# Separate DMA completion semaphores for the adjacency cuts, the x loads and the output stores in the two-layer graph kernel

A Trainium2 kernel in raw Bass, reviewed for correctness before it was run.

## The reference

~~~python
import numpy as np
import jax
import jax.numpy as jnp
def _softmax(x, axis=-1):
    return jax.nn.softmax(x, axis=axis)
def _gelu(x):
    return jax.nn.gelu(x, approximate=True)
def _silu(x):
    return jax.nn.silu(x)
def _sigmoid(x):
    return jax.nn.sigmoid(x)
def _layernorm(x, axis=-1, eps=1e-05):
    m = jnp.mean(x, axis=axis, keepdims=True)
    v = jnp.var(x, axis=axis, keepdims=True)
    return (x - m) / jnp.sqrt(v + eps)
def _scatter_add(tgt, idx, src, axis=0):
    return tgt.at[idx].add(src)
def _segment_sum(src, seg, n):
    return jax.ops.segment_sum(src, seg, n)
kernel_name = 'mk_adj_preln_d2_adj_r2_0f9d6b'
def setup_inputs(seed: int=0):
    np.random.seed(seed)
    _w = jnp.asarray
    def _rec_inputs():
        import jax
        import jax.numpy as jnp
        _gk = jax.random.key(seed)
        x = -0.0003929 + 0.9999 * jax.random.normal(jax.random.fold_in(_gk, 1), (8, 1024, 256), jnp.float32)
        _w = (1.0 + jnp.arange(1024, dtype=jnp.float32)) ** (-0.5)
        _w = _w / _w.mean()
        _pij = jnp.clip(0.00195312 * _w[:, None] * _w[None, :], 0.0, 1.0)
        _a = jax.random.uniform(jax.random.fold_in(_gk, 2), (1024, 1024)) < _pij
        _a = jnp.logical_or(_a, jnp.swapaxes(_a, -1, -2))
        _a = jnp.logical_or(_a, jnp.eye(1024, dtype=bool))
        _af = _a.astype(jnp.float32)
        _af = _af * jax.random.uniform(jax.random.fold_in(_gk, 3), (1024, 1024), jnp.float32, 0.05, 1)
        adj = _af
        return (x, adj)
    x, adj = _rec_inputs()
    def _L0_gnn_setup():
        import jax, jax.numpy as jnp
        import numpy as np
        B, N, F_IN, F_OUT = (16, 1024, 256, 256)
        key = jax.random.key(seed)
        k1, k2, k3 = jax.random.split(key, 3)
        x = jax.random.normal(k1, (B, N, F_IN), dtype=jnp.float32)
        adj = jax.random.uniform(k2, (N, N), dtype=jnp.float32)
        bound = np.sqrt(6.0 / F_OUT)
        weight = jax.random.uniform(k3, (F_IN, F_OUT), dtype=jnp.float32, minval=-bound, maxval=bound)
        bias = jnp.zeros((F_OUT,), dtype=jnp.float32)
        return {'x': x, 'adj': adj, 'weight': weight, 'bias': bias}
    _L0_gnn_all = _L0_gnn_setup()
    _L0_gnn_in = {k: v for k, v in _L0_gnn_all.items() if k in ('weight', 'bias')}
    del _L0_gnn_all
    def _L1_gnn_setup():
        import jax, jax.numpy as jnp
        import numpy as np
        ALPHA = 0.2
        key = jax.random.key(seed)
        k0, k1, k2, k3 = jax.random.split(key, 4)
        B, N, C, F = (64, 512, 256, 256)
        x = jax.random.normal(k0, (B, N, C), dtype=jnp.float32)
        W = jax.random.normal(k1, (C, F), dtype=jnp.float32) * (1.414 / np.sqrt(C + F))
        a = jax.random.normal(k2, (2 * F, 1), dtype=jnp.float32) * (1.414 / np.sqrt(2 * F + 1))
        beta = jnp.ones((1,), dtype=jnp.float32)
        mask = (jax.random.uniform(k3, (N, N)) < 0.3).astype(jnp.float32)
        return {'x': x, 'W': W, 'a': a, 'beta': beta, 'mask': mask}
    _L1_gnn_all = _L1_gnn_setup()
    _L1_gnn_in = {k: v for k, v in _L1_gnn_all.items() if k in ('W', 'a', 'beta')}
    del _L1_gnn_all
    return {'x': x, 'adj': adj, 'L0_gnn_weight': _L0_gnn_in['weight'], 'L0_gnn_bias': _L0_gnn_in['bias'], 'L1_gnn_W': _L1_gnn_in['W'], 'L1_gnn_a': _L1_gnn_in['a'], 'L1_gnn_beta': _L1_gnn_in['beta']}
def reference(x, adj, L0_gnn_weight, L0_gnn_bias, L1_gnn_W, L1_gnn_a, L1_gnn_beta):
    import jax
    import jax.numpy as jnp
    def _L0_gnn_ref(x, adj, weight, bias):
        import jax, jax.numpy as jnp
        import numpy as np
        B, N, F_IN, F_OUT = (16, 1024, 256, 256)
        deg = adj.sum(axis=1)
        deg_inv_sqrt = jnp.where(deg > 0, jax.lax.rsqrt(deg), 0.0)
        norm_adj = adj * deg_inv_sqrt[:, None] * deg_inv_sqrt[None, :]
        support = jnp.einsum('bni,io->bno', x, weight)
        output = jnp.einsum('nm,bmo->bno', norm_adj, support)
        return output + bias
    def _L1_gnn_ref(x, W, a, beta, mask):
        import jax, jax.numpy as jnp
        import numpy as np
        ALPHA = 0.2
        F_ = W.shape[1]
        h = jnp.einsum('bnc,cf->bnf', x, W)
        a1, a2 = (a[:F_, 0], a[F_:, 0])
        s1 = jnp.einsum('bnf,f->bn', h, a1)
        s2 = jnp.einsum('bnf,f->bn', h, a2)
        e = jax.nn.leaky_relu(s1[:, :, None] + s2[:, None, :], negative_slope=ALPHA)
        e = e * mask[None, :, :]
        att = jax.nn.softmax(e, axis=2)
        h_prime = jnp.einsum('bij,bjf->bif', att, h)
        return jax.nn.elu(h_prime + beta * h)
    h = jnp.maximum(_layernorm(x, axis=-1), 0.0)
    x = x + _L0_gnn_ref(h, adj, L0_gnn_weight, L0_gnn_bias)
    h = jnp.maximum(_layernorm(x, axis=-1), 0.0)
    x = x + _L1_gnn_ref(h, L1_gnn_W, L1_gnn_a, L1_gnn_beta, adj)
    return x
_drawn_inputs = setup_inputs
def setup_inputs(seed=0):
    import zlib
    import numpy as np
    out = dict(_drawn_inputs(seed))
    spreads = {'L0_gnn_bias': (0.0, 0.1)}
    factors = {'L1_gnn_a': 8.0}
    for name, (base, spread) in spreads.items():
        noise = np.random.default_rng([zlib.crc32(name.encode()), seed]).standard_normal(out[name].shape)
        drawn = base * np.exp(spread * noise) if base else spread * noise
        out[name] = jnp.asarray(drawn.astype(out[name].dtype))
    for name, factor in factors.items():
        out[name] = (out[name] * factor).astype(out[name].dtype)
    return out
~~~

## The kernel before

This version failed with a semaphore race:

~~~text
SemaphoreRace: PE (I-1743) waits for semaphore $101 adj_loaded >= 16, which can be met by SP (I-52) (incremented it to 16) and also by SP (I-55) (incremented it to 64): on hardware the wait may pass after either.
~~~

~~~python
from contextlib import ExitStack
import concourse.bass as bass
from concourse import mybir
ALU = mybir.AluOpType
ACT = mybir.ActivationFunctionType
AX = mybir.AxisListType
F32 = mybir.dt.float32
F16 = mybir.dt.float16
P = 128
B, N, C = 8, 1024, 256
NT = N // P
CT = C // P
HALF = 512
NK = N // HALF
TK = HALF // P
GROUPS = NK * CT
EPS = 1e-5
SLOPE = 0.2
ADJ_SCALE = 8.0
W_SCALE = 16.0
LOWEST = -3.0e38
RING = 4
ELU_RING = 2
PAIRS = 3
def two_layers(nc, x, adj, w0, bias, w1, a, beta, out):
    with ExitStack() as ctx:
        def sb(name, shape, dt):
            return ctx.enter_context(nc.sbuf_tensor(name, shape, dt))
        def sem(name):
            return ctx.enter_context(nc.semaphore(name))
        adj_rows = sb("adj_rows", [P, NT, N], F32)
        adjT_hi = sb("adjT_hi", [P, NT, N], F16)
        adjT_lo = sb("adjT_lo", [P, NT, N], F16)
        xin = sb("xin", [P, 2, NT, C], F32)
        xmid = sb("xmid", [P, 2, NT, C], F32)
        h_f32 = sb("h_f32", [P, NT, C], F32)
        h1_hi = sb("h1_hi", [P, NT, C], F16)
        h1_lo = sb("h1_lo", [P, NT, C], F16)
        h2_hi = sb("h2_hi", [P, 2, NT, C], F16)
        h2_lo = sb("h2_lo", [P, 2, NT, C], F16)
        u_hi = sb("u_hi", [P, CT, HALF], F16)
        u_lo = sb("u_lo", [P, CT, HALF], F16)
        v_hi = sb("v_hi", [P, CT, HALF], F16)
        v_lo = sb("v_lo", [P, CT, HALF], F16)
        pT_hi = sb("pT_hi", [P, NK, NT, HALF], F16)
        pT_lo = sb("pT_lo", [P, NK, NT, HALF], F16)
        score = sb("score", [P, RING, N], F32)
        s2_rows = sb("s2_rows", [P, N], F32)
        elu_neg = sb("elu_neg", [P, ELU_RING, C], F32)
        elu_pos = sb("elu_pos", [P, ELU_RING, C], F32)
        ident = sb("ident", [P, P], F32)
        ones = sb("ones", [P, P], F32)
        bias_rows = sb("bias_rows", [P, C], F32)
        w0_hi = sb("w0_hi", [P, CT, C], F16)
        w0_lo = sb("w0_lo", [P, CT, C], F16)
        w1_hi = sb("w1_hi", [P, CT, C], F16)
        w1_lo = sb("w1_lo", [P, CT, C], F16)
        wa_rows = sb("wa_rows", [P, 2, C], F32)
        beta_col = sb("beta_col", [P, 1], F32)
        a_cols = sb("a_cols", [P, 2 * CT], F32)
        neg_half = sb("neg_half", [P, NT], F32)
        deg = sb("deg", [P, NT], F32)
        deg_pos = sb("deg_pos", [P, NT], F32)
        dinv = sb("dinv", [P, NT], F32)
        dinv_out = sb("dinv_out", [P, NT], F32)
        st1 = sb("st1", [P, NT, 6], F32)
        mv1 = sb("mv1", [P, NT, 2], F32)
        ve1 = sb("ve1", [P, NT], F32)
        rs1 = sb("rs1", [P, NT], F32)
        sc1 = sb("sc1", [P, NT], F32)
        mr1 = sb("mr1", [P, NT], F32)
        sh1 = sb("sh1", [P, NT], F32)
        st2 = sb("st2", [P, NT, 6], F32)
        mv2 = sb("mv2", [P, NT, 2], F32)
        ve2 = sb("ve2", [P, NT], F32)
        sc2 = sb("sc2", [P, NT], F32)
        mr2 = sb("mr2", [P, NT], F32)
        sh2 = sb("sh2", [P, NT], F32)
        s1_col = sb("s1_col", [P, 2, NT], F32)
        s1_col4 = sb("s1_col4", [P, 2, NT], F32)
        s2_col = sb("s2_col", [P, NT], F32)
        dots_out = sb("dots_out", [P, C], F32)
        max5 = sb("max5", [P, NT], F32)
        neg_max = sb("neg_max", [P, NT], F32)
        row_sum = sb("row_sum", [P, 2, NT], F32)
        beta_sum = sb("beta_sum", [P, NT], F32)
        sum_scaled = sb("sum_scaled", [P, NT], F32)
        inv_sum = sb("inv_sum", [P, 2, NT], F32)
        w0_raw = score[:, 0, 0:CT * C].rearrange("p (k c) -> p k c", k=CT)
        w1_raw = score[:, 0, CT * C:2 * CT * C].rearrange("p (k c) -> p k c", k=CT)
        w1T = score[:, 1, 0:CT * C].rearrange("p (k c) -> p k c", k=CT)
        a_wide = score[:, 1, CT * C:CT * C + 4 * P].rearrange("p (k c) -> p k c", k=2 * CT)
        mix_ps = ctx.enter_context(nc.psum_tensor("mix_ps", [P, 2, HALF], F32))
        proj_ps = ctx.enter_context(nc.psum_tensor("proj_ps", [P, TK, C], F32))
        tr_ps = ctx.enter_context(nc.psum_tensor("tr_ps", [P, 2, N], F32))
        small_loaded, adj_loaded, x_loaded, out_stored = map(sem, ("small_loaded", "adj_loaded", "x_loaded", "out_stored"))
        consts = sem("consts")
        wide_made, wT_tr, wT_made, wa_done, wa_made = map(sem, ("wide_made", "wT_tr", "wT_made", "wa_done", "wa_made"))
        w_split, w_scaled, deg_made, dinv_made = map(sem, ("w_split", "w_scaled", "deg_made", "dinv_made"))
        adjT_tr, adjT_hi_made, adjT_lo_made = map(sem, ("adjT_tr", "adjT_hi_made", "adjT_lo_made"))
        bn1, stats1, norm1_step, norm1, h1_made, h1_hi_made, h1_split, biased = map(
            sem, ("bn1", "stats1", "norm1_step", "norm1", "h1_made", "h1_hi_made", "h1_split", "biased"))
        u_done, u_hi_made, u_split, p0_done, x1_made = map(sem, ("u_done", "u_hi_made", "u_split", "p0_done", "x1_made"))
        bn2, stats2, norm2_step, norm2, h2_made, h2_hi_made, h2_split = map(
            sem, ("bn2", "stats2", "norm2_step", "norm2", "h2_made", "h2_hi_made", "h2_split"))
        dots, dots4, s2_diag, s2_done, s2_made = map(sem, ("dots", "dots4", "s2_diag", "s2_done", "s2_made"))
        relu_made, leaky, masked, neg_max_made, exp_made, beta_made, p_made = map(
            sem, ("relu_made", "leaky", "masked", "neg_max_made", "exp_made", "beta_made", "p_made"))
        p_tr, pT_hi_made, pT_split = map(sem, ("p_tr", "pT_hi_made", "pT_split"))
        v_done, v_hi_made, v_split, p1_done = map(sem, ("v_done", "v_hi_made", "v_split", "p1_done"))
        scaled, inv_made = map(sem, ("scaled", "inv_made"))
        elu_exp, elu_relu, elu_low, elu_sum, out_made = map(sem, ("elu_exp", "elu_relu", "elu_low", "elu_sum", "out_made"))
        adj_cols = adj.rearrange("(t p) m -> p t m", p=P)
        x_rows = x.rearrange("b (t p) c -> b p t c", p=P)
        out_rows = out.rearrange("b (t p) c -> b p t c", p=P)
        ADJ_CUTS = 4
        CUT = N // ADJ_CUTS
        def wait(eng, semaphore, value):
            if not isinstance(value, int) or value > 0:
                eng.wait_ge(semaphore, value)
        passed = sem("passed")
        def wait_first(eng, semaphore, value):
            if not isinstance(value, int):
                eng.wait_ge(semaphore, value)
                eng.sem_inc(passed, 1)
            elif value > 0:
                eng.wait_ge(semaphore, value)
        def of(rows, batch):
            if isinstance(batch, int):
                return rows[batch]
            return rows[bass.ds(batch, 1)].rearrange("o p t c -> p (o t) c")
        def iterations(eng, run):
            run(-1, -1)
            run(0, 0)
            with eng.Fori(0, PAIRS) as q:
                run(q * 2 + 1, 1)
                run(q * 2 + 2, 2)
            run(B - 1, B - 1)
            run(B, B)
        def has_prev(s): return s >= 1
        def has_attn(s): return 0 <= s < B
        def has_next(s): return s < B - 1
        block = ctx.enter_context(nc.Block())
        @block.sync
        def _(sp):
            for cut in range(ADJ_CUTS):
                sp.dma_start(adj_rows[:, :, cut * CUT:(cut + 1) * CUT],
                             adj_cols[:, :, cut * CUT:(cut + 1) * CUT]).then_inc(adj_loaded, 16)
            def load(b, s):
                wait(sp, x1_made, NT * (b - 1))
                sp.dma_start(xin[:, s % 2], of(x_rows, b)).then_inc(x_loaded, 16)
            def store(b, s):
                for k in range(NK):
                    sp.wait_ge(out_made, ELU_RING + NT * b + TK * (k + 1))
                    sp.dma_start(of(out_rows, b)[:, k * TK:(k + 1) * TK],
                                 xmid[:, s % 2, k * TK:(k + 1) * TK]).then_inc(out_stored, 16)
            load(0, 0)
            load(1, 1)
            load(2, 2)
            with sp.Fori(0, 2) as q:
                for c in range(2):
                    load(q * 2 + c + 3, c + 3)
                    store(q * 2 + c, c)
            load(7, 7)
            for b in range(4, B):
                store(b, b)
            sp.wait_ge(out_stored, 16 * NK * B)
        @block.gpsimd
        def _(pool):
            pool.memset(elu_neg[:], 0.0).then_inc(out_made, ELU_RING)
            pool.memset(ident[:], 0.0).then_inc(consts, 1)
            pool.memset(ones[:], 1.0).then_inc(consts, 1)
            pool.memset(neg_half[:], -0.5).then_inc(consts, 1)
            pool.wait_ge(consts, 3)
            pool.affine_select(out=ident[:], in_=ident[:], compare_op=ALU.not_equal, fill=1.0, base=0,
                               pattern=[[-1, P]], channel_multiplier=1).then_inc(consts, 1)
            pool.wait_ge(deg_made, NT)
            pool.tensor_scalar(deg_pos[:], deg[:], 0.0, None, ALU.is_gt).then_inc(dinv_made, 1)
            pool.tensor_scalar(dinv_out[:], deg[:], 1.2e-38, None, ALU.max).then_inc(dinv_made, 1)
            pool.wait_ge(dinv_made, 2)
            pool.tensor_tensor(dinv[:], dinv_out[:], neg_half[:], ALU.pow).then_inc(dinv_made, 1)
            pool.wait_ge(dinv_made, 3)
            pool.tensor_tensor(dinv[:], dinv[:], deg_pos[:], ALU.mult).then_inc(dinv_made, 1)
            pool.wait_ge(dinv_made, 4)
            pool.tensor_scalar(dinv_out[:], dinv[:], 1.0 / (ADJ_SCALE * W_SCALE), None, ALU.mult).then_inc(dinv_made, 1)
            def norm_1(bb, k):
                t = slice(k * TK, (k + 1) * TK)
                n = 4 * (NK * bb + k)
                wait_first(pool, stats1, NT * bb + TK * (k + 1))
                pool.tensor_scalar(ve1[:, t], mv1[:, t, 1], EPS, None, ALU.add).then_inc(norm1_step, 1)
                pool.wait_ge(norm1_step, n + 1)
                pool.tensor_tensor(rs1[:, t], ve1[:, t], neg_half[:, t], ALU.pow).then_inc(norm1_step, 1)
                pool.wait_ge(norm1_step, n + 2)
                pool.tensor_tensor(sc1[:, t], rs1[:, t], dinv[:, t], ALU.mult).then_inc(norm1_step, 1)
                pool.wait_ge(norm1_step, n + 3)
                pool.tensor_tensor(mr1[:, t], mv1[:, t, 0], sc1[:, t], ALU.mult).then_inc(norm1_step, 1)
                wait_first(pool, norm1_step, n + 4)
                pool.tensor_scalar(sh1[:, t], mr1[:, t], -1.0, None, ALU.mult).then_inc(norm1, 1)
            def norm_2(bb, k):
                t = slice(k * TK, (k + 1) * TK)
                n = 3 * (NK * bb + k)
                wait_first(pool, stats2, NT * bb + TK * (k + 1))
                pool.tensor_scalar(ve2[:, t], mv2[:, t, 1], EPS, None, ALU.add).then_inc(norm2_step, 1)
                pool.wait_ge(norm2_step, n + 1)
                pool.tensor_tensor(sc2[:, t], ve2[:, t], neg_half[:, t], ALU.pow).then_inc(norm2_step, 1)
                pool.wait_ge(norm2_step, n + 2)
                pool.tensor_tensor(mr2[:, t], mv2[:, t, 0], sc2[:, t], ALU.mult).then_inc(norm2_step, 1)
                wait_first(pool, norm2_step, n + 3)
                pool.tensor_scalar(sh2[:, t], mr2[:, t], -1.0, None, ALU.mult).then_inc(norm2, 1)
            def split_1(bb, k):
                for t in range(k * TK, (k + 1) * TK):
                    if t == 0:
                        wait(pool, u_done, GROUPS * bb)
                    wait_first(pool, h1_made, NT * bb + t + 1)
                    pool.tensor_copy(h1_hi[:, t], h_f32[:, t]).then_inc(h1_hi_made, 1)
                    pool.wait_ge(h1_hi_made, NT * bb + t + 1)
                    pool.tensor_tensor(h1_lo[:, t], h_f32[:, t], h1_hi[:, t], ALU.subtract).then_inc(h1_split, 1)
            def split_2(bb, s, k):
                for t in range(k * TK, (k + 1) * TK):
                    if t == 0:
                        wait(pool, v_done, GROUPS * (bb - 1))
                    wait_first(pool, h2_made, NT * bb + t + 1)
                    pool.tensor_copy(h2_hi[:, s % 2, t], h_f32[:, t]).then_inc(h2_hi_made, 1)
                    pool.wait_ge(h2_hi_made, NT * bb + t + 1)
                    pool.tensor_tensor(h2_lo[:, s % 2, t], h_f32[:, t], h2_hi[:, s % 2, t], ALU.subtract).then_inc(h2_split, 1)
            def add_bias(bb, s):
                for t in range(NT):
                    pool.wait_ge(h1_made, NT * bb + t + 1)
                    pool.tensor_tensor(xin[:, s % 2, t], xin[:, s % 2, t], bias_rows[:], ALU.add).then_inc(biased, 1)
            def output(bb, s, k):
                for t in range(k * TK, (k + 1) * TK):
                    pool.wait_ge(elu_low, NT * bb + t + 1)
                    pool.tensor_tensor(xmid[:, s % 2, t], xmid[:, s % 2, t], elu_neg[:, t % ELU_RING], ALU.add).then_inc(elu_sum, 1)
                    pool.wait_ge(elu_sum, NT * bb + t + 1)
                    pool.tensor_tensor(xmid[:, s % 2, t], xmid[:, s % 2, t], elu_pos[:, t % ELU_RING], ALU.add).then_inc(out_made, 1)
            def run(b, s):
                if has_next(s):
                    norm_1(b + 1, 0)
                    norm_1(b + 1, 1)
                if has_prev(s):
                    output(b - 1, s - 1, 0)
                if has_next(s):
                    split_1(b + 1, 0)
                    split_1(b + 1, 1)
                    add_bias(b + 1, s + 1)
                if has_prev(s):
                    output(b - 1, s - 1, 1)
                if has_next(s):
                    norm_2(b + 1, 0)
                    split_2(b + 1, s + 1, 0)
                    norm_2(b + 1, 1)
                    split_2(b + 1, s + 1, 1)
            pool.wait_ge(dinv_made, 5)
            pool.wait_ge(small_loaded, 16 * 5)
            iterations(pool, run)
        @block.scalar
        def _(act):
            act.dma_start(w0_raw, w0.rearrange("(k p) c -> p k c", p=P)).then_inc(small_loaded, 16)
            act.dma_start(w1_raw, w1.rearrange("(k p) c -> p k c", p=P)).then_inc(small_loaded, 16)
            act.dma_start(a_cols[:], a.rearrange("(k p) o -> p (k o)", p=P), allow_slow_non_contiguous=True).then_inc(small_loaded, 16)
            act.dma_start(bias_rows[:], bias.rearrange("(o c) -> o c", o=1).broadcast_to([P, C])).then_inc(small_loaded, 16)
            act.dma_start(beta_col[:], beta.rearrange("(o c) -> o c", o=1).broadcast_to([P, 1])).then_inc(small_loaded, 16)
            act.wait_ge(small_loaded, 16 * 5)
            act.activation(w0_hi[:], w0_raw, ACT.Copy, scale=W_SCALE).then_inc(w_scaled, 1)
            act.activation(w1_hi[:], w1_raw, ACT.Copy, scale=W_SCALE).then_inc(w_scaled, 1)
            for m in range(NT):
                act.wait_ge(adjT_tr, m + 1)
                act.activation(adjT_hi[:, m], tr_ps[:, m % 2], ACT.Copy, scale=ADJ_SCALE).then_inc(adjT_hi_made, 1)
            def norm_relu_1(bb, s, k):
                act.wait_ge(norm1, NK * bb + k + 1)
                for t in range(k * TK, (k + 1) * TK):
                    act.activation(h_f32[:, t], xin[:, s % 2, t], ACT.Relu, bias=sh1[:, t:t + 1],
                                   scale=sc1[:, t:t + 1]).then_inc(h1_made, 1)
            def norm_relu_2(bb, s, k):
                act.wait_ge(norm2, NK * bb + k + 1)
                for t in range(k * TK, (k + 1) * TK):
                    act.wait_ge(h1_split, NT * bb + t + 1)
                    act.activation(h_f32[:, t], xmid[:, s % 2, t], ACT.Relu, bias=sh2[:, t:t + 1],
                                   scale=sc2[:, t:t + 1]).then_inc(h2_made, 1)
            def keep_s2(b, s):
                wait(act, leaky, NT * b)
                act.wait_ge(s2_done, b + 1)
                act.activation(s2_rows[:], tr_ps[:, s % 2], ACT.Copy).then_inc(s2_made, 1)
            def relu(b, s, t):
                if t == 0:
                    act.wait_ge(dots4, NK * b + NK)
                    act.wait_ge(s2_made, b + 1)
                wait(act, p_tr, NT * b + t + 1 - RING)
                act.activation(score[:, t % RING], s2_rows[:], ACT.Relu, bias=s1_col4[:, s % 2, t:t + 1],
                               scale=4.0).then_inc(relu_made, 1)
            def exp(b, s, t):
                act.wait_ge(neg_max_made, NT * b + t + 1)
                act.activation(score[:, t % RING], score[:, t % RING], ACT.Exp, bias=neg_max[:, t:t + 1],
                               scale=SLOPE, accum_out=row_sum[:, s % 2, t:t + 1]).then_inc(exp_made, 1)
            def hi_pT(b, s, t):
                k = t // TK
                if t % TK == 0:
                    wait(act, v_done, GROUPS * (b - 1) + CT * (k + 1))
                act.wait_ge(p_tr, NT * b + t + 1)
                act.activation(pT_hi[:, k, :, (t % TK) * P:(t % TK + 1) * P],
                               tr_ps[:, (s + t + 1) % 2].rearrange("p (j i) -> p j i", j=NT),
                               ACT.Copy).then_inc(pT_hi_made, 1)
            def hi_u(bb, g):
                wait(act, p0_done, NT * bb + TK * (g // CT))
                act.wait_ge(u_done, GROUPS * bb + g + 1)
                act.activation(u_hi[:, g % CT], mix_ps[:, g % 2], ACT.Copy).then_inc(u_hi_made, 1)
            def hi_v(bb, g):
                wait(act, p1_done, NT * bb + TK * (g // CT))
                act.wait_ge(v_done, GROUPS * bb + g + 1)
                act.activation(v_hi[:, g % CT], mix_ps[:, g % 2], ACT.Copy).then_inc(v_hi_made, 1)
            def elu(bb, s, k):
                act.wait_ge(inv_made, NK * bb + k + 1)
                for t in range(k * TK, (k + 1) * TK):
                    act.wait_ge(out_made, ELU_RING + NT * bb + t + 1 - ELU_RING)
                    act.wait_ge(p1_done, NT * bb + t + 1)
                    inv = inv_sum[:, s % 2, t:t + 1]
                    act.activation(elu_neg[:, t % ELU_RING], proj_ps[:, t % TK], ACT.Exp, scale=inv).then_inc(elu_exp, 1)
                    act.activation(elu_pos[:, t % ELU_RING], proj_ps[:, t % TK], ACT.Relu, scale=inv).then_inc(elu_relu, 1)
            def run(b, s):
                if has_prev(s):
                    elu(b - 1, s - 1, 0)
                if has_attn(s):
                    keep_s2(b, s)
                    relu(b, s, 0)
                    relu(b, s, 1)
                if has_next(s):
                    norm_relu_1(b + 1, s + 1, 0)
                for t in range(NT):
                    if has_attn(s):
                        exp(b, s, t)
                        if t + 2 < NT:
                            relu(b, s, t + 2)
                        if t >= 1:
                            hi_pT(b, s, t - 1)
                    if t == 0 and has_next(s):
                        norm_relu_1(b + 1, s + 1, 1)
                    if t in (0, 1) and has_prev(s):
                        hi_v(b - 1, 2 + t)
                    if t == 3 and has_prev(s):
                        elu(b - 1, s - 1, 1)
                    if t == 5 and has_next(s):
                        norm_relu_2(b + 1, s + 1, 0)
                    if t in (2, 3, 4, 5) and has_next(s):
                        hi_u(b + 1, t - 2)
                    if t in (6, 7) and has_attn(s):
                        hi_v(b, t - 6)
                if has_attn(s):
                    hi_pT(b, s, NT - 1)
                if has_next(s):
                    norm_relu_2(b + 1, s + 1, 1)
            act.wait_ge(dinv_made, 5)
            iterations(act, run)
        @block.tensor
        def _(pe):
            def product(dst, left, right, first, last):
                pe.matmul(dst, left[0], right[0], start=first, stop=False)
                pe.matmul(dst, left[0], right[1], start=False, stop=False)
                return pe.matmul(dst, left[1], right[0], start=False, stop=last)
            pe.wait_ge(consts, 4)
            pe.wait_ge(small_loaded, 16 * 5)
            for k in range(CT):
                for f in range(CT):
                    mm = pe.transpose(proj_ps[:, f, k * P:(k + 1) * P], w1_raw[:, k, f * P:(f + 1) * P], ident[:])
            mm.then_inc(wT_tr, 1)
            pe.wait_ge(wT_made, 1)
            pe.wait_ge(wide_made, 4)
            for i in range(2):
                for f in range(CT):
                    mm = pe.matmul(proj_ps[:, 2 + i], a_wide[:, i * CT + f], w1T[:, f], start=f == 0, stop=f == CT - 1)
            mm.then_inc(wa_done, 1)
            for m in range(NT):
                pe.wait_ge(adj_loaded, 16 * (m * P // CUT + 1))
                if m >= 2:
                    pe.wait_ge(adjT_lo_made, m - 1)
                for n in range(NT):
                    mm = pe.transpose(tr_ps[:, m % 2, n * P:(n + 1) * P], adj_rows[:, n, m * P:(m + 1) * P], ident[:])
                mm.then_inc(adjT_tr, 1)
            def mix_u(bb, g):
                k, c = g // CT, g % CT
                cols = slice(c * P, (c + 1) * P)
                rows = slice(k * HALF, (k + 1) * HALF)
                for m in range(NT):
                    if g == 0:
                        pe.wait_ge(h1_split, NT * bb + m + 1)
                    mm = product(mix_ps[:, g % 2], (h1_hi[:, m, cols], h1_lo[:, m, cols]),
                                 (adjT_hi[:, m, rows], adjT_lo[:, m, rows]), m == 0, m == NT - 1)
                mm.then_inc(u_done, 1)
            def mix_v(bb, s, g):
                k, c = g // CT, g % CT
                cols = slice(c * P, (c + 1) * P)
                pe.wait_ge(pT_split, NT * bb + TK * (k + 1))
                for m in range(NT):
                    if g == 0:
                        pe.wait_ge(h2_split, NT * bb + m + 1)
                    mm = product(mix_ps[:, g % 2], (h2_hi[:, s % 2, m, cols], h2_lo[:, s % 2, m, cols]),
                                 (pT_hi[:, k, m], pT_lo[:, k, m]), m == 0, m == NT - 1)
                mm.then_inc(v_done, 1)
            def project(left_hi, left_lo, w_hi, w_lo, i, done):
                rows = slice(i * P, (i + 1) * P)
                for c in range(CT):
                    mm = product(proj_ps[:, i], (left_hi[:, c, rows], left_lo[:, c, rows]),
                                 (w_hi[:, c], w_lo[:, c]), c == 0, c == CT - 1)
                mm.then_inc(done, 1)
            def project_u(bb, s, k):
                pe.wait_ge(u_split, GROUPS * bb + CT * (k + 1))
                for i in range(TK):
                    if k == 1:
                        pe.wait_ge(x1_made, NT * bb + i + 1)
                    elif s >= 2:
                        pe.wait_ge(elu_relu, NT * (bb - 2) + TK + i + 1)
                    else:
                        wait(pe, x1_made, NT * (bb - 1) + TK + i + 1)
                    project(u_hi, u_lo, w0_hi, w0_lo, i, p0_done)
            def project_v(bb, s, k):
                pe.wait_ge(v_split, GROUPS * bb + CT * (k + 1))
                for i in range(TK):
                    if k == 1:
                        pe.wait_ge(elu_relu, NT * bb + i + 1)
                    elif s < B - 1:
                        pe.wait_ge(x1_made, NT * (bb + 1) + TK + i + 1)
                    else:
                        pe.wait_ge(elu_relu, NT * (bb - 1) + TK + i + 1)
                    project(v_hi, v_lo, w1_hi, w1_lo, i, p1_done)
            def spread_s2(b, s):
                wait(pe, pT_split, NT * b - 1)
                for t in range(NT):
                    pe.wait_ge(s2_diag, NT * b + t + 1)
                    mm = pe.matmul(tr_ps[:, s % 2, t * P:(t + 1) * P], ones[:], h_f32[:, t, 0:P], start=True, stop=True)
                mm.then_inc(s2_done, 1)
            def transpose_p(b, s, t):
                if t == 1:
                    pe.wait_ge(s2_made, b + 1)
                else:
                    wait(pe, pT_split, NT * b + t - 1 if t else NT * b)
                pe.wait_ge(p_made, NT * b + t + 1)
                for j in range(NT):
                    mm = pe.transpose(tr_ps[:, (s + t + 1) % 2, j * P:(j + 1) * P],
                                      score[:, t % RING, j * P:(j + 1) * P], ident[:])
                mm.then_inc(p_tr, 1)
            def run(b, s):
                if has_prev(s):
                    project_v(b - 1, s - 1, 0)
                if has_attn(s):
                    spread_s2(b, s)
                for t in range(NT):
                    if t in (0, 1) and has_prev(s):
                        pe.wait_ge(v_split, GROUPS * (b - 1) + t + 1)
                        mix_v(b - 1, s - 1, 2 + t)
                    if t in (2, 3) and has_next(s):
                        if has_prev(s):
                            pe.wait_ge(v_split, GROUPS * (b - 1) + t + 1)
                        else:
                            wait(pe, u_split, GROUPS * b + t + 1)
                        mix_u(b + 1, t - 2)
                    if t in (4, 5) and has_next(s):
                        pe.wait_ge(u_split, GROUPS * (b + 1) + t - 3)
                        mix_u(b + 1, t - 2)
                    if t in (6, 7) and has_attn(s):
                        if has_next(s):
                            pe.wait_ge(u_split, GROUPS * (b + 1) + t - 3)
                        else:
                            pe.wait_ge(v_split, GROUPS * (b - 1) + t - 3)
                        mix_v(b, s, t - 6)
                    if t == 2 and has_prev(s):
                        project_v(b - 1, s - 1, 1)
                    if t == 4 and has_next(s):
                        project_u(b + 1, s + 1, 0)
                    if t == 6 and has_next(s):
                        project_u(b + 1, s + 1, 1)
                    if has_attn(s):
                        transpose_p(b, s, t)
            pe.wait_ge(adjT_lo_made, NT)
            pe.wait_ge(w_split, 2)
            pe.wait_ge(wa_made, 1)
            iterations(pe, run)
        @block.vector
        def _(dve):
            dve.wait_ge(small_loaded, 16 * 5)
            dve.wait_ge(consts, 4)
            for i in range(2 * CT):
                dve.tensor_scalar(a_wide[:, i], ones[:], a_cols[:, i:i + 1], None, ALU.mult).then_inc(wide_made, 1)
            dve.wait_ge(wT_tr, 1)
            dve.tensor_copy(w1T, proj_ps[:, 0:CT]).then_inc(wT_made, 1)
            dve.wait_ge(w_scaled, 2)
            dve.scalar_tensor_tensor(w0_lo[:], w0_raw, W_SCALE, w0_hi[:], ALU.mult, ALU.subtract).then_inc(w_split, 1)
            dve.scalar_tensor_tensor(w1_lo[:], w1_raw, W_SCALE, w1_hi[:], ALU.mult, ALU.subtract).then_inc(w_split, 1)
            dve.wait_ge(wa_done, 1)
            dve.tensor_copy(wa_rows[:], proj_ps[:, 2:4]).then_inc(wa_made, 1)
            for m in range(NT):
                dve.wait_ge(adjT_hi_made, m + 1)
                dve.scalar_tensor_tensor(adjT_lo[:, m], tr_ps[:, m % 2], ADJ_SCALE, adjT_hi[:, m], ALU.mult,
                                         ALU.subtract).then_inc(adjT_lo_made, 1)
            dve.wait_ge(adj_loaded, 16 * ADJ_CUTS)
            for t in range(NT):
                dve.reduce_sum(deg[:, t:t + 1], adj_rows[:, t], AX.X).then_inc(deg_made, 1)
            def stats_1(bb, s):
                wait(dve, x_loaded, (bb + 1) * 16)
                for t in range(NT):
                    dve.bn_stats(st1[:, t], xin[:, s % 2, t]).then_inc(bn1, 1)
                for t in range(NT):
                    wait_first(dve, bn1, NT * bb + t + 1)
                    dve.bn_aggr(mv1[:, t], st1[:, t]).then_inc(stats1, 1)
            def x1_stats_2(bb, s, k):
                tiles = range(k * TK, (k + 1) * TK)
                wait(dve, out_stored, 16 * (NK * (bb - 2) + k + 1))
                for t in tiles:
                    dve.wait_ge(biased, NT * bb + t + 1)
                    dve.wait_ge(p0_done, NT * bb + t + 1)
                    dve.scalar_tensor_tensor(xmid[:, s % 2, t], proj_ps[:, t % TK], dinv_out[:, t:t + 1],
                                             xin[:, s % 2, t], ALU.mult, ALU.add).then_inc(x1_made, 1)
                for t in tiles:
                    dve.wait_ge(x1_made, NT * bb + t + 1)
                    dve.bn_stats(st2[:, t], xmid[:, s % 2, t]).then_inc(bn2, 1)
                for t in tiles:
                    wait_first(dve, bn2, NT * bb + t + 1)
                    dve.bn_aggr(mv2[:, t], st2[:, t]).then_inc(stats2, 1)
            def dots_2(bb, s, k):
                tiles = range(k * TK, (k + 1) * TK)
                for t in tiles:
                    dve.wait_ge(h2_made, NT * bb + t + 1)
                    dve.tensor_tensor_reduce(dots_out[:], h_f32[:, t], wa_rows[:, 0], 1.0, 0.0, ALU.mult,
                                             ALU.add, s1_col[:, s % 2, t:t + 1]).then_inc(dots, 1)
                    dve.wait_ge(h2_split, NT * bb + t + 1)
                    dve.tensor_tensor_reduce(h_f32[:, t], h_f32[:, t], wa_rows[:, 1], 1.0, 0.0, ALU.mult,
                                             ALU.add, s2_col[:, t:t + 1]).then_inc(dots, 1)
                for t in tiles:
                    dve.wait_ge(dots, 2 * (NT * bb + t + 1))
                    dve.tensor_scalar(h_f32[:, t, 0:P], ident[:], s2_col[:, t:t + 1], None, ALU.mult).then_inc(s2_diag, 1)
                dve.tensor_scalar(s1_col4[:, s % 2, k * TK:(k + 1) * TK], s1_col[:, s % 2, k * TK:(k + 1) * TK],
                                  4.0, None, ALU.mult).then_inc(dots4, 1)
            def score_max(b, s, t):
                dve.wait_ge(relu_made, NT * b + t + 1)
                dve.scalar_tensor_tensor(score[:, t % RING], s2_rows[:], s1_col[:, s % 2, t:t + 1], score[:, t % RING],
                                         ALU.add, ALU.add).then_inc(leaky, 1)
                wait_first(dve, leaky, NT * b + t + 1)
                dve.tensor_tensor_reduce(score[:, t % RING], score[:, t % RING], adj_rows[:, t], 1.0, LOWEST, ALU.mult,
                                         ALU.max, max5[:, t:t + 1]).then_inc(masked, 1)
                dve.wait_ge(masked, NT * b + t + 1)
                dve.tensor_scalar(neg_max[:, t:t + 1], max5[:, t:t + 1], -SLOPE, None, ALU.mult).then_inc(neg_max_made, 1)
            def add_beta(b, s, t):
                dve.wait_ge(exp_made, NT * b + t + 1)
                dve.tensor_scalar(beta_sum[:, t:t + 1], row_sum[:, s % 2, t:t + 1], beta_col[:, 0:1], None,
                                  ALU.mult).then_inc(beta_made, 1)
                dve.wait_ge(beta_made, NT * b + t + 1)
                diag = score[:, t % RING, t * P:(t + 1) * P]
                dve.scalar_tensor_tensor(diag, ident[:], beta_sum[:, t:t + 1], diag, ALU.mult, ALU.add).then_inc(p_made, 1)
            def invert_sums(b, s, k):
                t = slice(k * TK, (k + 1) * TK)
                dve.tensor_scalar(sum_scaled[:, t], row_sum[:, s % 2, t], W_SCALE, None, ALU.mult).then_inc(scaled, 1)
                dve.wait_ge(scaled, NK * b + k + 1)
                dve.reciprocal(inv_sum[:, s % 2, t], sum_scaled[:, t]).then_inc(inv_made, 1)
            def lo_pT(b, s, t):
                k = t // TK
                cols = slice((t % TK) * P, (t % TK + 1) * P)
                dve.wait_ge(pT_hi_made, NT * b + t + 1)
                dve.scalar_tensor_tensor(pT_lo[:, k, :, cols], tr_ps[:, (s + t + 1) % 2].rearrange("p (j i) -> p j i", j=NT),
                                         1.0, pT_hi[:, k, :, cols], ALU.mult, ALU.subtract).then_inc(pT_split, 1)
            def lo_u(bb, g):
                dve.wait_ge(u_hi_made, GROUPS * bb + g + 1)
                dve.scalar_tensor_tensor(u_lo[:, g % CT], mix_ps[:, g % 2], 1.0, u_hi[:, g % CT],
                                         ALU.mult, ALU.subtract).then_inc(u_split, 1)
            def lo_v(bb, g):
                dve.wait_ge(v_hi_made, GROUPS * bb + g + 1)
                dve.scalar_tensor_tensor(v_lo[:, g % CT], mix_ps[:, g % 2], 1.0, v_hi[:, g % CT],
                                         ALU.mult, ALU.subtract).then_inc(v_split, 1)
            def elu_neg_part(bb, k):
                for t in range(k * TK, (k + 1) * TK):
                    dve.wait_ge(elu_relu, NT * bb + t + 1)
                    dve.tensor_scalar(elu_neg[:, t % ELU_RING], elu_neg[:, t % ELU_RING], 1.0, -1.0, ALU.min, ALU.add).then_inc(elu_low, 1)
            def run(b, s):
                if has_next(s):
                    stats_1(b + 1, s + 1)
                if has_prev(s):
                    elu_neg_part(b - 1, 0)
                if has_attn(s):
                    score_max(b, s, 0)
                for t in range(NT):
                    if has_attn(s):
                        if t + 1 < NT:
                            score_max(b, s, t + 1)
                        add_beta(b, s, t)
                        if t >= 1:
                            lo_pT(b, s, t - 1)
                        if t == 4:
                            invert_sums(b, s, 0)
                    if t in (0, 1) and has_prev(s):
                        lo_v(b - 1, 2 + t)
                    if t == 3 and has_prev(s):
                        elu_neg_part(b - 1, 1)
                    if t == 6 and has_next(s):
                        dots_2(b + 1, s + 1, 0)
                    if t in (2, 3, 4, 5) and has_next(s):
                        lo_u(b + 1, t - 2)
                    if t in (6, 7) and has_attn(s):
                        lo_v(b, t - 6)
                    if t == 4 and has_next(s):
                        x1_stats_2(b + 1, s + 1, 0)
                    if t == 6 and has_next(s):
                        x1_stats_2(b + 1, s + 1, 1)
                if has_attn(s):
                    invert_sums(b, s, 1)
                    lo_pT(b, s, NT - 1)
                if has_next(s):
                    dots_2(b + 1, s + 1, 1)
            dve.wait_ge(wa_made, 1)
            dve.wait_ge(dinv_made, 5)
            iterations(dve, run)
_INS = ["x", "adj", "L0_gnn_weight", "L0_gnn_bias", "L1_gnn_W", "L1_gnn_a", "L1_gnn_beta"]
def kernel(**inputs):
    import numpy as np
    import concourse.bacc as bacc
    from concourse.bass_utils import run_bass_kernel_spmd
    nc = bacc.Bacc("TRN2", target_bir_lowering=False, num_devices=1)
    arrays, args = {}, []
    for name in _INS:
        a = np.ascontiguousarray(inputs[name])
        arrays["in_" + name] = a
        args.append(nc.dram_tensor("in_" + name, a.shape, mybir.dt.from_np(a.dtype), kind="ExternalInput").ap())
    args.append(nc.dram_tensor("out_x", inputs["x"].shape, F32, kind="ExternalOutput").ap())
    two_layers(nc, *args)
    r = run_bass_kernel_spmd(nc, [arrays], core_ids=[0])
    return r.results[0]["out_x"]
~~~

## The change

The change gives every adjacency, x or output DMA that may be in flight beside another of its kind its own semaphore. There is one per adjacency column cut, one per parity of the x input buffer, and one per parity and half of the output buffer. The loop index `q` is passed to each engine's `run`, so that the VectorE waits can be stated as per-parity counts, `(q + s // 2) * 16`. A wait on one of these then names exactly one transfer, and the rest of the pipeline keeps its order.

~~~diff
--- before.py
+++ after.py
@@ -20,8 +20,10 @@
 W_SCALE = 16.0
 LOWEST = -3.0e38
 RING = 4
 ELU_RING = 2
+ADJ_CUTS = 4
+CUT = N // ADJ_CUTS
 PAIRS = 3
 def two_layers(nc, x, adj, w0, bias, w1, a, beta, out):
     with ExitStack() as ctx:
         def sb(name, shape, dt):
@@ -92,9 +94,12 @@
         a_wide = score[:, 1, CT * C:CT * C + 4 * P].rearrange("p (k c) -> p k c", k=2 * CT)
         mix_ps = ctx.enter_context(nc.psum_tensor("mix_ps", [P, 2, HALF], F32))
         proj_ps = ctx.enter_context(nc.psum_tensor("proj_ps", [P, TK, C], F32))
         tr_ps = ctx.enter_context(nc.psum_tensor("tr_ps", [P, 2, N], F32))
-        small_loaded, adj_loaded, x_loaded, out_stored = map(sem, ("small_loaded", "adj_loaded", "x_loaded", "out_stored"))
+        small_loaded = sem("small_loaded")
+        adj_loaded = [sem(f"adj_loaded_{cut}") for cut in range(ADJ_CUTS)]
+        x_loaded = [sem(f"x_loaded_{parity}") for parity in range(2)]
+        out_stored = [[sem(f"out_stored_{parity}_{k}") for k in range(NK)] for parity in range(2)]
         consts = sem("consts")
         wide_made, wT_tr, wT_made, wa_done, wa_made = map(sem, ("wide_made", "wT_tr", "wT_made", "wa_done", "wa_made"))
         w_split, w_scaled, deg_made, dinv_made = map(sem, ("w_split", "w_scaled", "deg_made", "dinv_made"))
         adjT_tr, adjT_hi_made, adjT_lo_made = map(sem, ("adjT_tr", "adjT_hi_made", "adjT_lo_made"))
@@ -112,10 +117,8 @@
         elu_exp, elu_relu, elu_low, elu_sum, out_made = map(sem, ("elu_exp", "elu_relu", "elu_low", "elu_sum", "out_made"))
         adj_cols = adj.rearrange("(t p) m -> p t m", p=P)
         x_rows = x.rearrange("b (t p) c -> b p t c", p=P)
         out_rows = out.rearrange("b (t p) c -> b p t c", p=P)
-        ADJ_CUTS = 4
-        CUT = N // ADJ_CUTS
         def wait(eng, semaphore, value):
             if not isinstance(value, int) or value > 0:
                 eng.wait_ge(semaphore, value)
         passed = sem("passed")
@@ -129,32 +132,32 @@
             if isinstance(batch, int):
                 return rows[batch]
             return rows[bass.ds(batch, 1)].rearrange("o p t c -> p (o t) c")
         def iterations(eng, run):
-            run(-1, -1)
-            run(0, 0)
+            run(-1, -1, 0)
+            run(0, 0, 0)
             with eng.Fori(0, PAIRS) as q:
-                run(q * 2 + 1, 1)
-                run(q * 2 + 2, 2)
-            run(B - 1, B - 1)
-            run(B, B)
+                run(q * 2 + 1, 1, q)
+                run(q * 2 + 2, 2, q)
+            run(B - 1, B - 1, 0)
+            run(B, B, 0)
         def has_prev(s): return s >= 1
         def has_attn(s): return 0 <= s < B
         def has_next(s): return s < B - 1
         block = ctx.enter_context(nc.Block())
         @block.sync
         def _(sp):
             for cut in range(ADJ_CUTS):
                 sp.dma_start(adj_rows[:, :, cut * CUT:(cut + 1) * CUT],
-                             adj_cols[:, :, cut * CUT:(cut + 1) * CUT]).then_inc(adj_loaded, 16)
+                             adj_cols[:, :, cut * CUT:(cut + 1) * CUT]).then_inc(adj_loaded[cut], 16)
             def load(b, s):
                 wait(sp, x1_made, NT * (b - 1))
-                sp.dma_start(xin[:, s % 2], of(x_rows, b)).then_inc(x_loaded, 16)
+                sp.dma_start(xin[:, s % 2], of(x_rows, b)).then_inc(x_loaded[s % 2], 16)
             def store(b, s):
                 for k in range(NK):
                     sp.wait_ge(out_made, ELU_RING + NT * b + TK * (k + 1))
                     sp.dma_start(of(out_rows, b)[:, k * TK:(k + 1) * TK],
-                                 xmid[:, s % 2, k * TK:(k + 1) * TK]).then_inc(out_stored, 16)
+                                 xmid[:, s % 2, k * TK:(k + 1) * TK]).then_inc(out_stored[s % 2][k], 16)
             load(0, 0)
             load(1, 1)
             load(2, 2)
             with sp.Fori(0, 2) as q:
@@ -163,9 +166,11 @@
                     store(q * 2 + c, c)
             load(7, 7)
             for b in range(4, B):
                 store(b, b)
-            sp.wait_ge(out_stored, 16 * NK * B)
+            for parity in range(2):
+                for k in range(NK):
+                    sp.wait_ge(out_stored[parity][k], 16 * (B // 2))
         @block.gpsimd
         def _(pool):
             pool.memset(elu_neg[:], 0.0).then_inc(out_made, ELU_RING)
             pool.memset(ident[:], 0.0).then_inc(consts, 1)
@@ -232,9 +237,9 @@
                     pool.wait_ge(elu_low, NT * bb + t + 1)
                     pool.tensor_tensor(xmid[:, s % 2, t], xmid[:, s % 2, t], elu_neg[:, t % ELU_RING], ALU.add).then_inc(elu_sum, 1)
                     pool.wait_ge(elu_sum, NT * bb + t + 1)
                     pool.tensor_tensor(xmid[:, s % 2, t], xmid[:, s % 2, t], elu_pos[:, t % ELU_RING], ALU.add).then_inc(out_made, 1)
-            def run(b, s):
+            def run(b, s, q):
                 if has_next(s):
                     norm_1(b + 1, 0)
                     norm_1(b + 1, 1)
                 if has_prev(s):
@@ -315,9 +320,9 @@
                     act.wait_ge(p1_done, NT * bb + t + 1)
                     inv = inv_sum[:, s % 2, t:t + 1]
                     act.activation(elu_neg[:, t % ELU_RING], proj_ps[:, t % TK], ACT.Exp, scale=inv).then_inc(elu_exp, 1)
                     act.activation(elu_pos[:, t % ELU_RING], proj_ps[:, t % TK], ACT.Relu, scale=inv).then_inc(elu_relu, 1)
-            def run(b, s):
+            def run(b, s, q):
                 if has_prev(s):
                     elu(b - 1, s - 1, 0)
                 if has_attn(s):
                     keep_s2(b, s)
@@ -368,9 +373,9 @@
                 for f in range(CT):
                     mm = pe.matmul(proj_ps[:, 2 + i], a_wide[:, i * CT + f], w1T[:, f], start=f == 0, stop=f == CT - 1)
             mm.then_inc(wa_done, 1)
             for m in range(NT):
-                pe.wait_ge(adj_loaded, 16 * (m * P // CUT + 1))
+                pe.wait_ge(adj_loaded[m * P // CUT], 16)
                 if m >= 2:
                     pe.wait_ge(adjT_lo_made, m - 1)
                 for n in range(NT):
                     mm = pe.transpose(tr_ps[:, m % 2, n * P:(n + 1) * P], adj_rows[:, n, m * P:(m + 1) * P], ident[:])
@@ -436,9 +441,9 @@
                 for j in range(NT):
                     mm = pe.transpose(tr_ps[:, (s + t + 1) % 2, j * P:(j + 1) * P],
                                       score[:, t % RING, j * P:(j + 1) * P], ident[:])
                 mm.then_inc(p_tr, 1)
-            def run(b, s):
+            def run(b, s, q):
                 if has_prev(s):
                     project_v(b - 1, s - 1, 0)
                 if has_attn(s):
                     spread_s2(b, s)
@@ -489,21 +494,22 @@
             for m in range(NT):
                 dve.wait_ge(adjT_hi_made, m + 1)
                 dve.scalar_tensor_tensor(adjT_lo[:, m], tr_ps[:, m % 2], ADJ_SCALE, adjT_hi[:, m], ALU.mult,
                                          ALU.subtract).then_inc(adjT_lo_made, 1)
-            dve.wait_ge(adj_loaded, 16 * ADJ_CUTS)
+            for cut in range(ADJ_CUTS):
+                dve.wait_ge(adj_loaded[cut], 16)
             for t in range(NT):
                 dve.reduce_sum(deg[:, t:t + 1], adj_rows[:, t], AX.X).then_inc(deg_made, 1)
-            def stats_1(bb, s):
-                wait(dve, x_loaded, (bb + 1) * 16)
+            def stats_1(bb, s, q):
+                dve.wait_ge(x_loaded[s % 2], (q + s // 2) * 16 + 16)
                 for t in range(NT):
                     dve.bn_stats(st1[:, t], xin[:, s % 2, t]).then_inc(bn1, 1)
                 for t in range(NT):
                     wait_first(dve, bn1, NT * bb + t + 1)
                     dve.bn_aggr(mv1[:, t], st1[:, t]).then_inc(stats1, 1)
-            def x1_stats_2(bb, s, k):
+            def x1_stats_2(bb, s, q, k):
                 tiles = range(k * TK, (k + 1) * TK)
-                wait(dve, out_stored, 16 * (NK * (bb - 2) + k + 1))
+                wait(dve, out_stored[s % 2][k], (q + s // 2) * 16)
                 for t in tiles:
                     dve.wait_ge(biased, NT * bb + t + 1)
                     dve.wait_ge(p0_done, NT * bb + t + 1)
                     dve.scalar_tensor_tensor(xmid[:, s % 2, t], proj_ps[:, t % TK], dinv_out[:, t:t + 1],
@@ -566,11 +572,11 @@
             def elu_neg_part(bb, k):
                 for t in range(k * TK, (k + 1) * TK):
                     dve.wait_ge(elu_relu, NT * bb + t + 1)
                     dve.tensor_scalar(elu_neg[:, t % ELU_RING], elu_neg[:, t % ELU_RING], 1.0, -1.0, ALU.min, ALU.add).then_inc(elu_low, 1)
-            def run(b, s):
+            def run(b, s, q):
                 if has_next(s):
-                    stats_1(b + 1, s + 1)
+                    stats_1(b + 1, s + 1, q)
                 if has_prev(s):
                     elu_neg_part(b - 1, 0)
                 if has_attn(s):
                     score_max(b, s, 0)
@@ -593,11 +599,11 @@
                         lo_u(b + 1, t - 2)
                     if t in (6, 7) and has_attn(s):
                         lo_v(b, t - 6)
                     if t == 4 and has_next(s):
-                        x1_stats_2(b + 1, s + 1, 0)
+                        x1_stats_2(b + 1, s + 1, q, 0)
                     if t == 6 and has_next(s):
-                        x1_stats_2(b + 1, s + 1, 1)
+                        x1_stats_2(b + 1, s + 1, q, 1)
                 if has_attn(s):
                     invert_sums(b, s, 1)
                     lo_pT(b, s, NT - 1)
                 if has_next(s):
~~~

## The check

The check is the build for the chip, then a run in the instruction-level simulator with its race detector on. The run must end, and the outputs must be finite and agree with the reference within bounds. The ways it can end:

A. it passes
B. a data race: two accesses to the same memory (SBUF, PSUM or DRAM) that nothing orders, a PSUM bank conflict among them
C. a semaphore race: a wait that different increments can meet, or an increment or clear that is not ordered with a wait and can change what the wait sees
D. deadlock or hang: instructions wait on each other for ever, whether the build finds the cycle, the simulator stops, or the run times out
E. NaN or inf turns up in an output or on the way
F. wrong values: finite, but they differ from the reference by more than the check allows
G. a read of memory that was never written or still holds another tile's data, or an access out of bounds
H. the build refuses the kernel: no space, an operand or instruction that the hardware rules do not allow, or a check of the builder such as low-precision accumulation
I. the chip stops the program with an error

## The review, before the run

**Adjacency.** Each `adj_loaded[cut]` receives one increment of 16. PE waits on `adj_loaded[m * P // CUT]`, so tiles m=0,1 use cut 0 and tiles 6,7 use cut 3. DVE waits on all four before `reduce_sum`. Safe.

**x loads.** `stats_1` waits for `(q + s // 2) * 16 + 16`.
- Batches 0 and 1 need 16. In the loop s=2 or 3 gives 32, 48, 64 for q=0,1,2, which are the second to fourth loads of that parity.
- Load b is issued after `x1_made >= NT*(b-1)`, which DVE reaches only after its wait for load b-2. Two loads on one semaphore are never in flight together.
- That wait also covers reuse of `xin`, because x1 follows `biased` and `h1_made`.

**Stores.** `x1_stats_2` waits for 0 (skipped) on batches 0 and 1, then 16, 32, 48.
- Batch 2 needs store 0, batch 4 needs stores 0 and 2, batch 6 needs three stores.
- Store b+2 follows x1 of b+2, hence store b's completion. The final 64 is four stores per semaphore. Safe.

**Other semaphores.** `small_loaded` is only awaited at its total of 80. Every compute semaphore that is awaited has one incrementing engine. `passed` has two, but nobody waits on it.

**Deadlock.** SP order was traced: load 4 needs x1(2), which needs store 0, and store 0 stands before load 4. The run-level chain also closes: `relu(t+2)`, `exp`, `add_beta`, `transpose_p`, `hi_pT`, `lo_pT`, with the u and v groups between.

**SBUF reuse.** The `score` ring (`p_tr`), `h_f32` (`h1_split`, `s2_done`), `h2` slots (`v_done`), `pT` halves, `elu_neg`/`elu_pos` (`out_made`) and setup data aliased in `score` are each ordered. Same-engine reads after writes have their own waits. The total is about 203 KiB per partition and did not change.

**PSUM.** `mix_ps` has one bank per group, and reuse waits for `u_split` or `v_split`. `tr_ps` has two banks per half, and the parity checks out, including `spread_s2` against tiles 6 and 7.

`proj_ps` deserves the least trust. It is `[P, TK, C]` in F32, 1 KiB per tile, so tiles 0,1 share one 2 KiB bank and tiles 2,3 the other. All its guards are per tile. The Trainium skill's PSUM page says that engines must be kept apart by bank and quadrant, not by address.

Several pairs are ordered by accident:
- x1 for k=0 comes after `lo_u` of g=2. That follows `hi_u`, which waits `p0_done >= NT*bb+4`, so all four projections are finished.
- `project_u` k=1 waits for `u_split` of g=3, which DVE raises after x1 k=0.
- `project_v` k=1 waits for `lo_v` of g=3, which follows `elu_neg_part(…, 0)`.

These pairs are not ordered:
- `project_u` k=1 against x1 k=1. DVE reads `proj_ps[:, 0]` once `p0_done >= NT*bb+5`, while PE goes straight on to `proj_ps[:, 1]` in the same bank. Nothing in `dots_2`, `biased` or `out_stored` waits for that second projection. This already holds for batch 0 in `run(-1, …)`.
- `project_v` k=0 against `elu(…, 0)`. ACT starts tile 0 on `p1_done >= NT*bb+1`, and PE writes tile 1 meanwhile.
- `project_v` k=1 against `elu(…, 1)` in `run(B, B, 0)`. No `hi_pT` stands between them there, and ACT is idle, so real overlap is very likely.

The bytes are disjoint, so a detector that works by bytes would be silent. One that works by bank would report PE against DVE or ACT. No line closes this.

**Accumulation.** Each group in a shared `proj_ps` bank finishes before the next `start`, so clearing the written-bits loses nothing.

**Numerics.** 0.2·(x + 4·relu(x)) is the leaky slope. The beta diagonal carries `row_sum`, the scales 8·16 and 16 are undone, and the fp16 hi/lo pairs stay in range. No fault found.

Chances: A 39, B 46, C 5, D 2, E 1, F 3, G 1, H 2, I 1.

Forecast: B

## The result

The version failed with a data race.

~~~text
RaceCondition: Single-core race (core 0)
WRITE(dots_out) without proper synchronization with prior op WRITE(dots_out) which is DVE instruction #57, but this WRITE is only synchronized with DVE instructions through #55.
Prior Instruction I-3788 : DVE TENSOR_TENSOR_REDUCE wait:S[h2_made]>=1 out=[dt.float32@dots_out_set:[[256, 128], [1, 256]], dt.float32@s1_col_set:[[16, 128], [1, 1]]] in=[dt.float32@h_f32_set:[[2048, 128], [1, 256]], dt.float32@wa_rows_set:[[512, 128], [1, 256]], 0, 1] isa_opcode=174 verify=True op_name=TENSOR_TENSOR_REDUCE rd1_en=True subdim=0 shape=CustomDveShape.TTSS imm2=0.0 row=1 perf_max=0 stateful=False 
Current Instruction I-3792 : DVE TENSOR_TENSOR_REDUCE wait:S[h2_made]>=2 out=[dt.float32@dots_out_set:[[256, 128], [1, 256]], dt.float32@s1_col_set+1:[[16, 128], [1, 1]]] in=[dt.float32@h_f32_set+256:[[2048, 128], [1, 256]], dt.float32@wa_rows_set:[[512, 128], [1, 256]], 0, 1] isa_opcode=174 verify=True op_name=TENSOR_TENSOR_REDUCE rd1_en=True subdim=0 shape=CustomDveShape.TTSS imm2=0.0 row=1 perf_max=0 stateful=False 
~~~

## The repair

A later version passed the same check. Against the failing version:

~~~diff
--- before.py
+++ after.py
@@ -128,6 +128,8 @@
                 eng.sem_inc(passed, 1)
             elif value > 0:
                 eng.wait_ge(semaphore, value)
+        def bank_end(t):
+            return t // 2 * 2 + 2
         def of(rows, batch):
             if isinstance(batch, int):
                 return rows[batch]
@@ -317,7 +319,7 @@
                 act.wait_ge(inv_made, NK * bb + k + 1)
                 for t in range(k * TK, (k + 1) * TK):
                     act.wait_ge(out_made, ELU_RING + NT * bb + t + 1 - ELU_RING)
-                    act.wait_ge(p1_done, NT * bb + t + 1)
+                    act.wait_ge(p1_done, NT * bb + bank_end(t))
                     inv = inv_sum[:, s % 2, t:t + 1]
                     act.activation(elu_neg[:, t % ELU_RING], proj_ps[:, t % TK], ACT.Exp, scale=inv).then_inc(elu_exp, 1)
                     act.activation(elu_pos[:, t % ELU_RING], proj_ps[:, t % TK], ACT.Relu, scale=inv).then_inc(elu_relu, 1)
@@ -410,21 +412,21 @@
                 pe.wait_ge(u_split, GROUPS * bb + CT * (k + 1))
                 for i in range(TK):
                     if k == 1:
-                        pe.wait_ge(x1_made, NT * bb + i + 1)
+                        pe.wait_ge(x1_made, NT * bb + bank_end(i))
                     elif s >= 2:
-                        pe.wait_ge(elu_relu, NT * (bb - 2) + TK + i + 1)
+                        pe.wait_ge(elu_relu, NT * (bb - 2) + TK + bank_end(i))
                     else:
-                        wait(pe, x1_made, NT * (bb - 1) + TK + i + 1)
+                        wait(pe, x1_made, NT * (bb - 1) + TK + bank_end(i))
                     project(u_hi, u_lo, w0_hi, w0_lo, i, p0_done)
             def project_v(bb, s, k):
                 pe.wait_ge(v_split, GROUPS * bb + CT * (k + 1))
                 for i in range(TK):
                     if k == 1:
-                        pe.wait_ge(elu_relu, NT * bb + i + 1)
+                        pe.wait_ge(elu_relu, NT * bb + bank_end(i))
                     elif s < B - 1:
-                        pe.wait_ge(x1_made, NT * (bb + 1) + TK + i + 1)
+                        pe.wait_ge(x1_made, NT * (bb + 1) + TK + bank_end(i))
                     else:
-                        pe.wait_ge(elu_relu, NT * (bb - 1) + TK + i + 1)
+                        pe.wait_ge(elu_relu, NT * (bb - 1) + TK + bank_end(i))
                     project(v_hi, v_lo, w1_hi, w1_lo, i, p1_done)
             def spread_s2(b, s):
                 wait(pe, pT_split, NT * b - 1)
@@ -511,7 +513,7 @@
                 wait(dve, out_stored[s % 2][k], (q + s // 2) * 16)
                 for t in tiles:
                     dve.wait_ge(biased, NT * bb + t + 1)
-                    dve.wait_ge(p0_done, NT * bb + t + 1)
+                    dve.wait_ge(p0_done, NT * bb + bank_end(t))
                     dve.scalar_tensor_tensor(xmid[:, s % 2, t], proj_ps[:, t % TK], dinv_out[:, t:t + 1],
                                              xin[:, s % 2, t], ALU.mult, ALU.add).then_inc(x1_made, 1)
                 for t in tiles:
@@ -523,6 +525,7 @@
             def dots_2(bb, s, k):
                 tiles = range(k * TK, (k + 1) * TK)
                 for t in tiles:
+                    wait(dve, dots, 2 * (NT * bb + t) - 1)
                     dve.wait_ge(h2_made, NT * bb + t + 1)
                     dve.tensor_tensor_reduce(dots_out[:], h_f32[:, t], wa_rows[:, 0], 1.0, 0.0, ALU.mult,
                                              ALU.add, s1_col[:, s % 2, t:t + 1]).then_inc(dots, 1)
~~~

## Which parts matter

Each of these was run through the same check:

- the repair without its part at lines 413 to 417 (from `pe.wait_ge(x1_made, NT * bb + i + 1)`) of the failing version: passed the check
- the repair without its part at lines 423 to 427 (from `pe.wait_ge(elu_relu, NT * bb + i + 1)`) of the failing version: passed the check
- only the part of the repair at lines 526 to 526 (from `dve.wait_ge(h2_made, NT * bb + t + 1)`) of the failing version: failed with a data race ("PsumBankConflict: PSUM bank conflict (core 0): DVE READ(proj_ps) and the earlier PE WRITE(proj_ps) both use PSUM bank 2, partitions 0-31, and nothing orders them: the earlier instruction is PE instruction #204 and engine DVE is only synchronized with PE instructions through #198. Two engines may not access one 2048-byte PSUM bank within the same 32-partition quadrant at the same time, reads included and whether or not their bytes overlap (here partitions 0-127 on PE and 0-127 on DVE): the bank is one single-ported RAM per partition and the hardware does ")
- the repair without its part at lines 320 to 320 (from `act.wait_ge(p1_done, NT * bb + t + 1)`) of the failing version: failed with a data race ("PsumBankConflict: PSUM bank conflict (core 0): Activation READ(proj_ps) and the earlier PE WRITE(proj_ps) both use PSUM bank 2, partitions 0-31, and nothing orders them: the earlier instruction is PE instruction #492 and engine Activation is only synchronized with PE instructions through #486. Two engines may not access one 2048-byte PSUM bank within the same 32-partition quadrant at the same time, reads included and whether or not their bytes overlap (here partitions 0-127 on PE and 0-127 on Activation): the bank is one single-ported RAM per partition a")
- the repair without its part at lines 514 to 514 (from `dve.wait_ge(p0_done, NT * bb + t + 1)`) of the failing version: failed with a data race ("PsumBankConflict: PSUM bank conflict (core 0): DVE READ(proj_ps) and the earlier PE WRITE(proj_ps) both use PSUM bank 2, partitions 0-31, and nothing orders them: the earlier instruction is PE instruction #204 and engine DVE is only synchronized with PE instructions through #198. Two engines may not access one 2048-byte PSUM bank within the same 32-partition quadrant at the same time, reads included and whether or not their bytes overlap (here partitions 0-127 on PE and 0-127 on DVE): the bank is one single-ported RAM per partition and the hardware does ")
- only the part of the repair at lines 131 to 131 (from `def of(rows, batch):`) of the failing version: failed with a data race, as before

## Why

The failing pair is in `dots_2`, which the change did not touch. Each tile starts with a `tensor_tensor_reduce` into the same scratch buffer, `dots_out[:]`. Nothing made the write for tile t+1 wait for the write for tile t.

Counting VectorE's instructions in code order shows where the message arises:
- setup: 4 for `a_wide`, 1 for `w1T`, 2 for `w0_lo` and `w1_lo`, 1 for `wa_rows`, 8 for `adjT_lo`, 8 for `deg`, making 24;
- `run(-1, -1, 0)`: 16 in `stats_1` (40), three `lo_u` (43), then `x1_stats_2` for k=0 with 4 sums, 4 `bn_stats` and 4 `bn_aggr` (55), then `lo_u` for g=3 (56);
- `dots_2(0, 0, 0)`: tile 0's first reduce is #57, its second is #58, and tile 1's first is #59.

This matches the message: prior #57 waits for `h2_made` >= 1, and the current instruction waits for `h2_made` >= 2.

The "through #55" can also be derived. Tile 1's wait on `h2_made` leads to ScalarE's `norm_relu_2`, which waits for `norm2`. Pool raised `norm2` after waiting for `stats2` at 4, which is the last `bn_aggr`, #55. So the wait proves that VectorE finished #55 and nothing later. The `h2_split` wait between the two writes comes from Pool, whose waits up to that point reach no further than #55. The `dots` waits stand in the next loop, after all four tiles.

The old code had the same lines. Its check stopped earlier, at `adj_loaded`. The per-cut, per-parity semaphores are not involved in this failure.

The line that removes the reported race is `wait(dve, dots, 2 * (NT * bb + t) - 1)`. The previous tile's first reduce is increment number 2·(NT·bb + t) − 1 of `dots`, so the wait ends exactly when that write is complete. For bb=0, t=0 the value is −1 and `wait` emits nothing. This is a true ordering, not a way to silence the check, although the order protects bytes that no line reads.

That line alone does not pass. The version also held PSUM bank conflicts in `proj_ps`, whose tiles 0,1 share one 2 KiB bank:
- Without `p0_done` at `bank_end(t)`, the tool reports a VectorE read against PE #204, synchronised through #198. Counting matmuls and transposes gives 72 for setup, 72 for three `mix_u`, 24 for `project_u` k=0, 24 for the fourth `mix_u`, making 192. The first two projections of k=1 then end at #198 and #204. So `x1_stats_2` for k=1 could read tile 0 while tile 1 was still being written.
- Without `p1_done` at `bank_end(t)` in `elu`, ScalarE's read of `proj_ps` conflicts with PE in the same way.

Both lines are therefore needed, together with the helper `bank_end`. The helper alone changes nothing and failed as before.

The parts in `project_u` and in `project_v` were each left out alone, and the check still passed. Neither is needed while the other is present. Leaving out both was not run. The smallest repair the runs support is the `dots` wait, the two changed consumer waits, the helper and one of those two parts; without either part it is not run.

Counting on, `run(-1, -1, 0)` ends at PE #216 and `run(0, 0, 0)` at #480, so #486 and #492 end the first two projections of `project_v` k=0 at the start of the loop body. The ScalarE report therefore belongs to `elu` for k=0 there, which is batch 0 if the count is that of the first trip.

## On a chip

For the reported pair no wrong output is to be expected: by the code nothing reads `dots_out`, and `s1_col` gets a separate column per tile, so here the checker objects to a missing order on scratch. The bank conflicts in the same version are another matter: by the Trainium skill's PSUM page, a TensorE write that overlaps a VectorE or ScalarE read of one bank and quadrant raises `PSUM_COLLISION` (status 1004) and mostly gives the reader wrong data.

## The review in hindsight

The letter was right, but the first failure was a pair the review never named. It rested its forecast on `proj_ps` bank conflicts. Two of those were confirmed by runs of parts of the repair: `x1_stats_2` k=1 against `project_u`, matching #198 and #204, and `elu` against PE writes. In the runs shown, those conflicts were reported with `dots_out` ordered.

The step that missed the first failure is "Same-engine reads after writes have their own waits." It covered reads only and said nothing of two writes by one engine to one buffer. The SBUF list went through `score`, `h_f32`, `h2`, `pT` and the ELU buffers, and left out `dots_out`, the one buffer written once per tile with no tile index.

The code showed the gap before any run. `dots_2` writes `dots_out[:]` with no tile index. Within one call, the only waits between the write for tile t and that for tile t+1 are `h2_split` and `h2_made`, from Pool and ScalarE. In the first batch, following either back to VectorE ends at `stats2`, before the write.

The review's argument that x1 for k=0 and the k=1 projections were "ordered by accident" is consistent with the runs: the report without the `p0_done` change is at k=1, and the `project_u` and `project_v` parts could each be left out.

## What to carry to other kernels

List scratch outputs that no line reads, such as the full-width result of a reduce wanted only for its accumulator, and check the order of one write against the next even on a single engine. A wait on another engine orders an instruction after its own engine's earlier work only as far as that other engine had, directly or through others, waited for it, so follow it back and count which instruction it proves complete. When PSUM tiles share a 2 KiB bank, check each read against the writes to the other tiles of that bank, and each write against the reads of them, and not only against its own tile. Clearing a semaphore race also lets the check go further, so look over the unchanged code again too.
